# A change to a kernel

A Trainium2 kernel in Tile. Each change is traced through the code before it is run; then its result is given, and at the end why.

## The reference

~~~python
import numpy as np
import jax
import jax.numpy as jnp
def _softmax(x, axis=-1):
    return jax.nn.softmax(x, axis=axis)
def _gelu(x):
    return jax.nn.gelu(x, approximate=True)
def _silu(x):
    return jax.nn.silu(x)
def _sigmoid(x):
    return jax.nn.sigmoid(x)
def _layernorm(x, axis=-1, eps=1e-5):
    m = jnp.mean(x, axis=axis, keepdims=True)
    v = jnp.var(x, axis=axis, keepdims=True)
    return (x - m) / jnp.sqrt(v + eps)
def _scatter_add(tgt, idx, src, axis=0):
    return tgt.at[idx].add(src)
def _segment_sum(src, seg, n):
    return jax.ops.segment_sum(src, seg, n)
kernel_name = 'mk_conv_preact_d1_conv_nchw256_345500'
def setup_inputs(seed: int = 0):
    np.random.seed(seed)
    _w = jnp.asarray
    def _rec_inputs():
        import jax
        import jax.numpy as jnp
        _gk = jax.random.key(seed)
        x = -0.0005153 + 1.001 * jax.random.normal(jax.random.fold_in(_gk, 1), (16, 256, 28, 28), jnp.float32)
        return x
    x = _rec_inputs()
    def _L0_conv_setup():
        import jax, jax.numpy as jnp
        import numpy as np
        EPS = 1e-05
        def amm_conv3x3(x, centroids, w_sub, stride=1):
            B = x.shape[0]
            C, k, s = centroids.shape
            patches = jax.lax.conv_general_dilated_patches(x, (3, 3), (stride, stride), 'SAME')
            Ho, Wo = (patches.shape[2], patches.shape[3])
            p = patches.reshape(B, C, s, Ho * Wo).transpose(0, 3, 1, 2)
            d = jnp.sum(p * p, axis=-1)[..., None] - 2.0 * jnp.einsum('bncs,cks->bnck', p, centroids) + jnp.sum(centroids * centroids, axis=-1)[None, None]
            attn = jax.nn.softmax(-d, axis=-1)
            lut = jnp.einsum('cks,cso->cko', centroids, w_sub)
            out = jnp.einsum('bnck,cko->bno', attn, lut)
            return out.transpose(0, 2, 1).reshape(B, -1, Ho, Wo)
        def bn_inference(x, gamma, beta, mean, var):
            inv = gamma * jax.lax.rsqrt(var + EPS)
            return x * inv[None, :, None, None] + (beta - mean * inv)[None, :, None, None]
        def se_layer(x, w1, b1, w2, b2):
            s = jnp.mean(x, axis=(2, 3))
            s = jax.nn.relu(s @ w1 + b1)
            s = jax.nn.sigmoid(s @ w2 + b2)
            return x * s[:, :, None, None]
        key = jax.random.key(seed)
        ks = jax.random.split(key, 8)
        B, C, H, W = (16, 256, 28, 28)
        k, s, red = (16, 9, 16)
        return {'x': jax.random.normal(ks[0], (B, C, H, W), jnp.float32), 'centroids1': jax.random.normal(ks[1], (C, k, s), jnp.float32), 'wsub1': jax.random.normal(ks[2], (C, s, C), jnp.float32) * 0.05, 'bn1_gamma': jnp.ones((C,), jnp.float32), 'bn1_beta': jnp.zeros((C,), jnp.float32), 'bn1_mean': jax.random.normal(ks[3], (C,), jnp.float32), 'bn1_var': jax.random.uniform(ks[4], (C,), jnp.float32), 'centroids2': jax.random.normal(ks[5], (C, k, s), jnp.float32), 'wsub2': jax.random.normal(ks[6], (C, s, C), jnp.float32) * 0.05, 'bn2_gamma': jnp.ones((C,), jnp.float32), 'bn2_beta': jnp.zeros((C,), jnp.float32), 'bn2_mean': jax.random.normal(jax.random.fold_in(key, 10), (C,), jnp.float32), 'bn2_var': jax.random.uniform(jax.random.fold_in(key, 11), (C,), jnp.float32), 'se_w1': jax.random.normal(ks[7], (C, C // red), jnp.float32) * 0.1, 'se_b1': jnp.zeros((C // red,), jnp.float32), 'se_w2': jax.random.normal(jax.random.fold_in(key, 12), (C // red, C), jnp.float32) * 0.1, 'se_b2': jnp.zeros((C,), jnp.float32)}
    _L0_conv_all = _L0_conv_setup()
    _L0_conv_in = {k: v for k, v in _L0_conv_all.items() if k in ('centroids1', 'wsub1', 'bn1_gamma', 'bn1_beta', 'bn1_mean', 'bn1_var', 'centroids2', 'wsub2', 'bn2_gamma', 'bn2_beta', 'bn2_mean', 'bn2_var', 'se_w1', 'se_b1', 'se_w2', 'se_b2', )}
    del _L0_conv_all
    return {
        "x": x,
        "L0_conv_centroids1": _L0_conv_in["centroids1"],
        "L0_conv_wsub1": _L0_conv_in["wsub1"],
        "L0_conv_bn1_gamma": _L0_conv_in["bn1_gamma"],
        "L0_conv_bn1_beta": _L0_conv_in["bn1_beta"],
        "L0_conv_bn1_mean": _L0_conv_in["bn1_mean"],
        "L0_conv_bn1_var": _L0_conv_in["bn1_var"],
        "L0_conv_centroids2": _L0_conv_in["centroids2"],
        "L0_conv_wsub2": _L0_conv_in["wsub2"],
        "L0_conv_bn2_gamma": _L0_conv_in["bn2_gamma"],
        "L0_conv_bn2_beta": _L0_conv_in["bn2_beta"],
        "L0_conv_bn2_mean": _L0_conv_in["bn2_mean"],
        "L0_conv_bn2_var": _L0_conv_in["bn2_var"],
        "L0_conv_se_w1": _L0_conv_in["se_w1"],
        "L0_conv_se_b1": _L0_conv_in["se_b1"],
        "L0_conv_se_w2": _L0_conv_in["se_w2"],
        "L0_conv_se_b2": _L0_conv_in["se_b2"],
    }
def reference(x, L0_conv_centroids1, L0_conv_wsub1, L0_conv_bn1_gamma, L0_conv_bn1_beta, L0_conv_bn1_mean, L0_conv_bn1_var, L0_conv_centroids2, L0_conv_wsub2, L0_conv_bn2_gamma, L0_conv_bn2_beta, L0_conv_bn2_mean, L0_conv_bn2_var, L0_conv_se_w1, L0_conv_se_b1, L0_conv_se_w2, L0_conv_se_b2):
    import jax
    import jax.numpy as jnp
    def _L0_conv_ref(x, centroids1, wsub1, bn1_gamma, bn1_beta, bn1_mean, bn1_var, centroids2, wsub2, bn2_gamma, bn2_beta, bn2_mean, bn2_var, se_w1, se_b1, se_w2, se_b2):
        import jax, jax.numpy as jnp
        import numpy as np
        EPS = 1e-05
        def amm_conv3x3(x, centroids, w_sub, stride=1):
            B = x.shape[0]
            C, k, s = centroids.shape
            patches = jax.lax.conv_general_dilated_patches(x, (3, 3), (stride, stride), 'SAME')
            Ho, Wo = (patches.shape[2], patches.shape[3])
            p = patches.reshape(B, C, s, Ho * Wo).transpose(0, 3, 1, 2)
            d = jnp.sum(p * p, axis=-1)[..., None] - 2.0 * jnp.einsum('bncs,cks->bnck', p, centroids) + jnp.sum(centroids * centroids, axis=-1)[None, None]
            attn = jax.nn.softmax(-d, axis=-1)
            lut = jnp.einsum('cks,cso->cko', centroids, w_sub)
            out = jnp.einsum('bnck,cko->bno', attn, lut)
            return out.transpose(0, 2, 1).reshape(B, -1, Ho, Wo)
        def bn_inference(x, gamma, beta, mean, var):
            inv = gamma * jax.lax.rsqrt(var + EPS)
            return x * inv[None, :, None, None] + (beta - mean * inv)[None, :, None, None]
        def se_layer(x, w1, b1, w2, b2):
            s = jnp.mean(x, axis=(2, 3))
            s = jax.nn.relu(s @ w1 + b1)
            s = jax.nn.sigmoid(s @ w2 + b2)
            return x * s[:, :, None, None]
        out = amm_conv3x3(x, centroids1, wsub1, stride=1)
        out = jax.nn.relu(bn_inference(out, bn1_gamma, bn1_beta, bn1_mean, bn1_var))
        out = amm_conv3x3(out, centroids2, wsub2, stride=1)
        out = bn_inference(out, bn2_gamma, bn2_beta, bn2_mean, bn2_var)
        out = se_layer(out, se_w1, se_b1, se_w2, se_b2)
        return jax.nn.relu(out + x)
    def _gn(v, G=32, eps=1e-5):
        B_, C_, H_, W_ = v.shape
        g = v.reshape(B_, G, C_ // G, H_, W_)
        m = jnp.mean(g, axis=(2, 3, 4), keepdims=True)
        s = jnp.var(g, axis=(2, 3, 4), keepdims=True)
        return ((g - m) / jnp.sqrt(s + eps)).reshape(v.shape)
    def _ln_c(v, eps=1e-6):
        m = jnp.mean(v, axis=1, keepdims=True)
        s = jnp.var(v, axis=1, keepdims=True)
        return (v - m) / jnp.sqrt(s + eps)
    def _ln_t(v, eps=1e-5):
        m = jnp.mean(v, axis=-1, keepdims=True)
        s = jnp.var(v, axis=-1, keepdims=True)
        return (v - m) / jnp.sqrt(s + eps)
    def _to_tokens(v):
        B_, C_, H_, W_ = v.shape
        return v.reshape(B_, C_, H_ * W_).transpose(0, 2, 1)
    def _from_tokens(t, like):
        B_, C_, H_, W_ = like.shape
        return t.transpose(0, 2, 1).reshape(B_, C_, H_, W_)
    x = x + _L0_conv_ref(_gn(x), L0_conv_centroids1, L0_conv_wsub1, L0_conv_bn1_gamma, L0_conv_bn1_beta, L0_conv_bn1_mean, L0_conv_bn1_var, L0_conv_centroids2, L0_conv_wsub2, L0_conv_bn2_gamma, L0_conv_bn2_beta, L0_conv_bn2_mean, L0_conv_bn2_var, L0_conv_se_w1, L0_conv_se_b1, L0_conv_se_w2, L0_conv_se_b2)
    return x
~~~

## The kernel

This version passes the check below. Parts that the changes do not touch are left out, as marked.

~~~python
from contextlib import ExitStack
import concourse.bass as bass
import concourse.tile as tile
from concourse import mybir
from concourse.masks import make_block_diagonal
from concourse._compat import with_exitstack
F32 = mybir.dt.float32
AF = mybir.ActivationFunctionType
ALU = mybir.AluOpType
AX = mybir.AxisListType
PSUM = bass.MemoryType.PSUM
DRAM = bass.MemoryType.DRAM
P = 128
H = W = 28
HW = H * W
NPAD = (H + 2) * W
K = 16
NCH = 2
NRT = 128
NT = NRT // 4
NQ = NT // 4
NLT = NQ * 9 // 4
ROWS = 9 * NCH
GN_EPS = 1e-5
BN_EPS = 1e-5
S_MIN, S_MAX = 1e-26, 1e32
ONE = ROWS
MROW = ONE + 1
SUM = 9
PXT = ((0, 384), (384, 400))
MAXED = (0, 4)
REACH = 5.0
SHIFT = (0.0, 35.0)
def chan(rt, j):
    return rt + NRT * j
def prow(j, s):
    return 9 * j + 3 * (s % 3) + s // 3
def ctile(i, t):
    return (i + t) % 4
def places():
    first = [chan(rt, j) for m in MAXED for rt in range(16 * m, 16 * m + 16) for j in range(NCH)]
    return first + [c for c in range(NCH * NRT) if c not in first]
# ... lines 43 to 62 left out
):
    nc = tc.nc
    B, C, _ = x.shape
    NB = C // P
    RED = se_w1.shape[1]
    const = ctx.enter_context(tc.tile_pool(name="const", bufs=1))
    dram = ctx.enter_context(tc.tile_pool(name="dram", bufs=1, space=DRAM))
    drot = ctx.enter_context(tc.tile_pool(name="drot", bufs=3, space=DRAM))
    small = ctx.enter_context(tc.tile_pool(name="small", bufs=3))
    p_acc = ctx.enter_context(tc.tile_pool(name="p_acc", bufs=1, space=PSUM))
    p_ring = ctx.enter_context(tc.tile_pool(name="p_ring", bufs=1, space=PSUM))
    gmat = const.tile([P, P], F32, name="gmat")
    make_block_diagonal(nc, gmat, 8)
    ctx.enter_context(tc.manual_schedule())
    ring = [p_ring.tile([P, 2, 512], F32, name=f"pair{i}") for i in range(3)]
    turn = [0]
    def pair():
        turn[0] += 1
        return ring[turn[0] % 3]
    def bank():
        return pair()[:, 0]
    def spare():
        return ring[(turn[0] + 1) % 3][:, 1]
    def view(t, off, dims):
        return bass.AP(t.tensor, t.offset + off, [list(d) for d in dims])
    d_pat = [dram.tile([NRT * ROWS, HW], F32, name=f"pat{i}") for i in range(4)]
    nc.scalar.preload_act_table_set("natural_log_exp_and_others")
    xpool = ctx.enter_context(tc.tile_pool(name="xpool", bufs=2))
    xs = {}
    def load_x(b, xb):
        t = xpool.tile([P, NB, HW], F32, tag="xt", name="xt")
        nc.gpsimd.dma_start(t, xb.rearrange("(b p) n -> p b n", p=P))
        xs[b] = t
    load_x(0, x[0])
    pts = [const.tile([P, 4, 400], F32, name=f"pt{i}") for i in range(4)]
    pms = [const.tile([P, 4, 400], F32, name=f"pm{i}") for i in range(2)]
    for t in pts + pms:
        nc.sync.dma_start(t[ONE::32], view(consts, 0, [[0, 4], [0, 4], [1, 400]]))
    def load(ap, name):
        t = const.tile(list(ap.shape), F32, name=name)
        nc.sync.dma_start(t, ap)
        return t
    vecs = load(vec, "vecs")
    nhalf_sb = load(nhalf, "nhalf_sb")
    mones_sb = const.tile([P, 2, 32], F32, name="mones_sb")
    nc.sync.dma_start(mones_sb, mones.rearrange("l p m -> p l m"))
    c2_sb = const.tile([P, NB, K * 9], F32, name="c2_sb")
    nc.sync.dma_start(c2_sb, cent2.rearrange("(b p) m -> p b m", p=P))
    hpool = ctx.enter_context(tc.tile_pool(name="hpool", bufs=1))
    sort_sb = hpool.tile([P, NB * HW], F32, tag="y", name="sort_sb")
# ... lines 113 to 117 left out
    wd = [load(wd1, "wd0"), const.tile([P, NT, 32], F32, name="wd1")]
    cw = [load(cw1, "cw0"), load(cw2, "cw1")]
    ws = [const.tile([P, NLT, C], F32, name=f"ws{l}") for l in range(2)]
    nc.gpsimd.memset(wd[1], 0.0)
    w1_sb = const.tile([P, NB, RED], F32, name="w1_sb")
    nc.sync.dma_start(w1_sb, se_w1.rearrange("(b p) r -> p b r", p=P))
    w2_sb = load(se_w2, "w2_sb")
    b1_sb = const.tile([RED, 1], F32, name="b1_sb")
    nc.sync.dma_start(b1_sb, se_b1.rearrange("(p o) -> p o", o=1))
    ims = [const.tile([P, NB, NPAD], F32, name=f"im{l}") for l in range(2)]
    sides = {dx: const.tile([P, NB, NPAD], F32, name=f"side{dx}") for dx in (0, 2)}
    def rows(t):
        return t.rearrange("p b (r w) -> p b r w", w=W)
    for t in ims + list(sides.values()):
        nc.vector.memset(rows(t)[:, :, 0 :: H + 1], 0.0)
    for dx, col in ((0, 0), (2, W - 1)):
        nc.vector.memset(rows(sides[dx])[:, :, 1 : H + 1, col : col + 1], 0.0)
    nc.vector.tensor_scalar_mul(gmat, gmat, 1.0 / 8.0)
    mhalf = const.tile([P, NB], F32, name="mhalf")
    nc.vector.memset(mhalf, -0.5)
    ones_sq = const.tile([P, P], F32, name="ones_sq")
# ... lines 139 to 141 left out
    mxs = [const.tile([P, 4, 32], F32, name=f"mx{i}") for i in range(2)]
    for t in mxs:
        nc.vector.memset(t, 0.0)
    totals = [const.tile([P, 13 * 8], F32, name=f"total{i}") for i in range(2)]
    for t in totals:
        nc.gpsimd.memset(t, 0.0)
    nb2_sb = const.tile([P, NB], F32, name="nb2_sb")
    nc.vector.tensor_scalar_mul(nb2_sb, vecs[:, :, 8], -1.0)
    def rsqrt(dst, src, eps, n):
        t = small.tile([P, n], F32, name="rs_t")
        nc.gpsimd.tensor_scalar(t, src, eps, None, op0=ALU.add)
        nc.gpsimd.tensor_tensor(dst, t, mhalf[:, :n], ALU.pow)
    bn = []
    def bn_setup():
        for l in range(2):
            ga, be, mu, va = (vecs[:, :, 4 * l + i] for i in range(4))
            sc = const.tile([P, NB], F32, name=f"bnsc{l}")
            sh = const.tile([P, NB], F32, name=f"bnsh{l}")
            rsqrt(sc, va, BN_EPS, NB)
            nc.vector.tensor_mul(sc, sc, ga)
            nc.vector.tensor_mul(sh, mu, sc)
            nc.vector.tensor_sub(sh, be, sh)
            bn.append((sc, sh))
    def scratch(n):
        return kpool.tile([P, 13, 64], F32, tag="k", name="scratch").rearrange("p i m -> p (i m)")[:, :n]
    def sort_channels():
        sc, sh = bn[0]
        key = small.tile([P, NB], F32, name="key")
        pos = scratch(NB * K * 9)
        nc.vector.tensor_scalar_max(pos, c2_sb.rearrange("p b m -> p (b m)"), 0.0)
        sums = small.tile([P, NB * K], F32, name="sums")
        nc.vector.tensor_reduce(sums, pos.rearrange("p (m s) -> p m s", s=9), axis=AX.X, op=ALU.add)
        nc.vector.tensor_reduce(key, sums.rearrange("p (b k) -> p b k", k=K), axis=AX.X, op=ALU.max)
        t = small.tile([P, NB], F32, name="key_t")
        nc.vector.tensor_scalar_mul(t, sc, -1.0)
        nc.vector.tensor_max(t, t, sc)
        nc.vector.scalar_tensor_tensor(t, t, REACH, sh, op0=ALU.mult, op1=ALU.add)
        nc.vector.tensor_mul(key, key, t)
        ps = bank()
        for b in range(NB):
            dg = scratch(P)
            nc.vector.tensor_scalar_mul(dg, ident, key[:, b : b + 1])
            nc.tensor.matmul(ps[:, b * P : (b + 1) * P], lhsT=ones_sq, rhs=dg, start=True, stop=True)
        row = tpool.tile([P, 832], F32, tag="z", name="row")[:, :C]
        nc.vector.tensor_copy(row, ps[:, :C])
        own = small.tile([P, NB], F32, name="key_own")
        rank = small.tile([P, NB], F32, name="rank")
        for b in range(NB):
            dg = scratch(P)
            nc.vector.tensor_mul(dg, row[:, b * P : (b + 1) * P], ident)
            nc.vector.tensor_reduce(own[:, b : b + 1], dg, axis=AX.X, op=ALU.add)
            gt = scratch(C)
            eq = scratch(C)
            nc.vector.tensor_scalar(gt, row, own[:, b : b + 1], None, op0=ALU.is_gt)
            nc.vector.tensor_scalar(eq, row, own[:, b : b + 1], None, op0=ALU.is_equal)
            nc.vector.tensor_mul(eq, eq, earlier[:, b])
            nc.vector.tensor_add(gt, gt, eq)
            nc.vector.tensor_reduce(rank[:, b : b + 1], gt, axis=AX.X, op=ALU.add)
            nc.vector.tensor_scalar(perm[:, b], ranks, rank[:, b : b + 1], None, op0=ALU.is_equal)
    def sort_bn():
        both = small.tile([P, NB, 2], F32, name="bn_both")
        for i in range(2):
            nc.vector.tensor_copy(both[:, :, i], bn[0][i])
        ps = bank()
        for v in range(NB):
            for b in range(NB):
                nc.tensor.matmul(
                    ps[:, 2 * v : 2 * v + 2], lhsT=perm[:, b, v * P : (v + 1) * P], rhs=both[:, b],
                    start=(b == 0), stop=(b == NB - 1),
                )
        for i in range(2):
            nc.vector.tensor_copy(bn[0][i], ps[:, i : 2 * NB : 2])
    PART = 384
    def part_of(ap, i):
        t = tpool.tile([P, 832], F32, tag="z", name="part")[:, : NB * PART].rearrange("p (b m) -> p b m", b=NB)
        nc.sync.dma_start(t, ap[:, i * PART : (i + 1) * PART].rearrange("(b p) m -> p b m", p=P))
        return t
    def sort_ws1(i):
        t = part_of(ws1, i)
        for j in range(PART // P):
            ps = bank()
            for b in range(NB):
                nc.tensor.matmul(
                    ps[:, :C], lhsT=t[:, b, j * P : (j + 1) * P], rhs=perm[:, b], start=(b == 0), stop=(b == NB - 1)
                )
            nc.scalar.copy(ws[0][:, i * PART // P + j], ps[:, :C])
    d_c2 = [dram.tile([C, K * 9], F32, name=f"dc2{i}") for i in range(2)]
    d_ws2 = dram.tile([C, 9 * C], F32, name="dws2")
    def by_position(ps, rhs, m):
        for v in range(NB):
            for b in range(NB):
                nc.tensor.matmul(
                    ps[:, v, :m], lhsT=perm[:, b, v * P : (v + 1) * P], rhs=rhs[:, b], start=(b == 0), stop=(b == NB - 1)
                )
    def sort_c2():
        ps = pair()
        by_position(ps, c2_sb, K * 9)
        for i in range(2):
            t = scratch(NB * K * 9).rearrange("p (b m) -> p b m", b=NB)
            if i == 0:
                nc.scalar.copy(t, ps[:, :, : K * 9])
            else:
                nc.scalar.copy(
                    t.rearrange("p b (s k) -> p b s k", k=K), ps[:, :, : K * 9].rearrange("p b (k s) -> p b s k", s=9)
                )
            nc.scalar.dma_start(view(d_c2[i], 0, [[K * 9, P], [P * K * 9, NB], [1, K * 9]]), t)
    def sort_ws2(i):
        t = part_of(wsub2, i)
        ps = pair()
        by_position(ps, t, PART)
        r = tpool.tile([P, 832], F32, tag="z", name="part")[:, : NB * PART].rearrange("p (b m) -> p b m", b=NB)
        nc.scalar.copy(r, ps[:, :, :PART])
        nc.scalar.dma_start(view(d_ws2, i * PART, [[9 * C, P], [P * 9 * C, NB], [1, PART]]), r)
    def place_wd2(j, s):
        m = K * 9
        nc.sync.dma_start(
            wd[1][prow(j, s) :: 32, :, K * j : K * j + K],
            view(d_c2[1], NRT * j * m + s * K, [[m, 4], [4 * m, NT], [1, K]]),
        )
    def place_cw2(c, t, j):
        i, m = (c - t) % 4, K * 9
        p = 32 * c + K * j
        nc.sync.dma_start(
            cw[1][p : p + K, t::4, K * j : K * j + 9],
            view(d_c2[0], (NRT * j + 4 * t + i) * m, [[9, K], [16 * m, NQ], [1, 9]]),
        )
    def place_ws2(i, t, j):
        p = 32 * i + 16 * t + 8 * j
        nc.sync.dma_start(
            ws[1][p : p + 8, : 2 * NQ],
            view(d_ws2, (NRT * j + 4 * t + i) * 9 * C, [[C, 8], [8 * 9 * C, 2 * NQ], [1, C]]),
        )
    def place_tail(i, j):
        nc.sync.dma_start(
            ws[1][32 * i + j : 32 * i + 32 : 2, 2 * NQ :],
            view(d_ws2, (NRT * j + i) * 9 * C + 8 * C, [[4 * 9 * C, 16], [64 * 9 * C, NQ // 4], [1, C]]),
        )
    def setup_codes(l):
        wf = wd[l].rearrange("p t m -> p (t m)")
        for c0 in range(0, NT * 32, 256):
            sq = tpool.tile([P, 832], F32, tag="z", name="sq")
            nc.gpsimd.tensor_tensor(sq[:, :256], wf[:, c0 : c0 + 256], wf[:, c0 : c0 + 256], ALU.mult)
            ps = bank()
            nc.tensor.matmul(ps[:, :256], lhsT=nhalf_sb, rhs=sq[:, :256], start=True, stop=True)
            nc.vector.tensor_add(wf[:, c0 : c0 + 256], wf[:, c0 : c0 + 256], ps[:, :256])
        nc.vector.tensor_add(wd[l], wd[l], mones_sb[:, l].unsqueeze(1).to_broadcast([P, NT, 32]))
    tpool = ctx.enter_context(tc.tile_pool(name="tpool", bufs=3))
    epool = ctx.enter_context(tc.tile_pool(name="epool", bufs=2))
    npool = ctx.enter_context(tc.tile_pool(name="npool", bufs=2))
    kpool = ctx.enter_context(tc.tile_pool(name="kpool", bufs=3))
    qpool = ctx.enter_context(tc.tile_pool(name="qpool", bufs=3))
    spool = ctx.enter_context(tc.tile_pool(name="spool", bufs=2))
    gst = {}
    nrm = {}
    def gn_stats(b, k):
        if k == 0:
            gst[b] = small.tile([P, NB, 2], F32, name="gn_mv")
        st = small.tile([P, 2, 6], F32, name="gn_st")
        for i in range(2):
            nc.vector.bn_stats(st[:, i, :], xs[b][:, k, i * (HW // 2) : (i + 1) * (HW // 2)])
        nc.vector.bn_aggr(gst[b][:, k, :], st)
    def gn_mean(b):
        mv = gst[b]
        ps = spare()[:, : 2 * NB]
        nc.tensor.matmul(ps, lhsT=gmat, rhs=mv.rearrange("p b t -> p (b t)"), start=True, stop=True)
        gm = small.tile([P, NB, 2], F32, name="gn_gm", bufs=6)
        nc.scalar.copy(gm.rearrange("p b t -> p (b t)"), ps)
        dv = small.tile([P, NB], F32, name="gn_dv")
        nc.gpsimd.tensor_sub(dv, mv[:, :, 0], gm[:, :, 0])
        nc.gpsimd.tensor_mul(dv, dv, dv)
        gst[b] = gm, dv
    def gn_var(b):
        gm, dv = gst.pop(b)
        ps = spare()[:, :NB]
        nc.tensor.matmul(ps, lhsT=gmat, rhs=dv, start=True, stop=True)
        var = small.tile([P, NB], F32, name="gn_var")
        nc.scalar.copy(var, ps)
        nc.gpsimd.tensor_add(var, var, gm[:, :, 1])
        rstd = small.tile([P, NB], F32, name="gn_rstd", bufs=6)
        rsqrt(rstd, var, GN_EPS, NB)
        nb = small.tile([P, NB], F32, name="gn_nb", bufs=6)
        nc.gpsimd.tensor_mul(nb, gm[:, :, 0], rstd)
        nc.gpsimd.tensor_scalar(nb, nb, -1.0, None, op0=ALU.mult)
        nrm[b] = rstd, nb
    def gn_apply(b, k):
        rstd, nb = nrm[b]
        nc.scalar.activation(
            ims[0][:, k, W : W + HW], xs[b][:, k], AF.Identity, bias=nb[:, k : k + 1], scale=rstd[:, k : k + 1]
        )
        if k == NB - 1:
            xs.pop(b)
    def shift(l, dx, k):
        img, to = rows(ims[l])[:, k, 1 : H + 1], rows(sides[dx])[:, k, 1 : H + 1]
        if dx == 0:
            nc.scalar.copy(to[:, :, 1:W], img[:, :, 0 : W - 1])
        else:
            nc.scalar.copy(to[:, :, 0 : W - 1], img[:, :, 1:W])
    STEPS = [(dx, k, h) for dx in (1, 0, 2) for k in range(NB) for h in range(2)]
    def to_pat(l, i, pat):
        dx, k, h = STEPS[i]
        p0, n = P // 2 * h, P // 2
        v = (ims[l] if dx == 1 else sides[dx])[p0 : p0 + n, k]
        nc.scalar.dma_start(
            view(pat, (ROWS * p0 + 9 * k + 3 * dx) * HW, [[ROWS * HW, n], [HW, 3], [1, HW]]),
            bass.AP(v.tensor, v.offset, [list(v.ap[0]), [W, 3], [1, HW]]),
        )
    ys = {}
    se = {}
    def se_hidden(b):
        _, ysum = ys[b]
        ps = spare()[:, :1]
        n = 0
        for k in range(NB):
            for i in range(2):
                nc.tensor.matmul(
                    ps[0:RED], lhsT=w1_sb[:, k, :], rhs=ysum[:, k, i : i + 1],
                    start=(n == 0), stop=(n == 2 * NB - 1),
                )
                n += 1
        hid = small.tile([RED, 1], F32, name="se_hid")
        nc.scalar.activation(hid, ps[0:RED], AF.Relu, bias=b1_sb, scale=1.0 / HW)
        se[b] = hid
    def se_gate(b):
        hid = se.pop(b)
        ps = spare()[:, :NB]
        for k in range(NB):
            nc.tensor.matmul(
                ps[:, k : k + 1], lhsT=w2_sb[:, k * P : (k + 1) * P], rhs=hid, start=True, stop=True
            )
        gt = small.tile([P, NB], F32, name="se_gt")
# ... lines 372 to 376 left out
    def se_scale(b):
        gt = se[b]
        nc.vector.tensor_scalar_add(gt, gt, 1.0)
        nc.vector.reciprocal(gt, gt)
        se[b] = gt
    def half(k, i):
        return slice(None), k, slice(i * (HW // 2), (i + 1) * (HW // 2))
    def gate(b, k, i):
        gt, nb = se[b], nrm[b][1]
        y = ys[b][0][half(k, i)]
        nc.scalar.activation(y, y, AF.Identity, bias=nb[:, k : k + 1], scale=gt[:, k : k + 1])
    def finish(b, k, i):
        y, xt = ys[b][0][half(k, i)], xs[b][half(k, i)]
        rstd, _ = nrm[b]
        nc.vector.scalar_tensor_tensor(y, xt, rstd[:, k : k + 1], y, op0=ALU.mult, op1=ALU.add)
    def relu(b, k, i):
        y = ys[b][0][half(k, i)]
        nc.scalar.activation(y, y, AF.Relu)
    def residual(b, k, i):
        y = ys[b][0][half(k, i)]
        nc.gpsimd.tensor_add(y, y, xs[b][half(k, i)])
    def store(b, ob):
        nc.gpsimd.dma_start(ob.rearrange("(b p) n -> p b n", p=P), ys.pop(b)[0])
        for d in (se, nrm, xs):
            d.pop(b)
    loads = {True: 0, False: 0}
    def patches(u):
        (px, n), mx = u["px"], u["maxed"]
        tiles = pms if mx else pts
        pt = tiles[loads[mx] % len(tiles)]
        u["mx"] = mxs[loads[mx] % 2]
        loads[mx] += 1
        for i in range(4):
            nc.sync.dma_start(
                pt[32 * i : 32 * i + ROWS, :, :n],
                view(u["pat"], (16 * u["m"] + i) * ROWS * HW + px, [[HW, ROWS], [4 * ROWS * HW, 4], [1, n]]),
            )
        u["pt"] = pt
    def logits(u, rows):
        l, n = u["l"], u["px"][1]
        ps = [pair(), pair()]
        for t in range(4):
            for i in range(4):
                c = 32 * ctile(i, t)
                nc.tensor.matmul(
                    ps[t // 2][c : c + 32, t % 2, :n],
                    lhsT=wd[l][32 * i : 32 * i + rows, 4 * u["m"] + t, :],
                    rhs=u["pt"][32 * i : 32 * i + rows, t, :n],
                    start=True, stop=True,
                )
        return ps
    def blocks(u):
        return (u["px"][1] + 31) // 32
    def a_logits(u):
        u["lg"] = logits(u, ONE + 1)
    def a_turn(u):
        nb = blocks(u)
        u["z"] = []
        for ps in u.pop("lg"):
            z = tpool.tile([P, 832], F32, tag="z", name="z")
            nc.vector.transpose(z[:, : 64 * nb].rearrange("p (t m) -> p t m", t=2), ps[:, :, : 32 * nb])
            u["z"].append(z)
    def a_max(u, v):
        nb = blocks(u)
        nc.vector.tensor_reduce(
            u["mx"][:, 2 * v : 2 * v + 2].rearrange("p t (j b) -> p t b j", j=2)[:, :, :nb],
            u["z"].pop(0)[:, : 64 * nb].rearrange("p (t b j k) -> p t b j k", t=2, j=2, k=K),
            axis=AX.X, op=ALU.max,
        )
    def m_turn(u):
        mt = small.tile([P, 4, 32], F32, name="mt")
        nc.vector.transpose(mt.rearrange("p a b -> p (a b)"), u["mx"].rearrange("p a b -> p (a b)"))
        u["mt"] = mt
    def m_out(u):
        d = drot.tile([4 * 256, 32], F32, tag="dm", name="dm")
        for p0, n in ((0, P), (P, 96)):
            nc.scalar.dma_start(view(d, 32 * p0, [[32, n], [256 * 32, 4], [1, 32]]), u["mt"][:n])
        u["dm"] = d
    def m_in(u):
        n = u["px"][1]
        for j in range(NCH):
            nc.scalar.dma_start(
                u["pt"][MROW + j :: 32, :, :n],
                view(u["dm"], j * 512, [[1024, 4], [256 * 32 + 1024, 4], [1, n]]),
            )
    def b_logits(u):
        u["lg"] = logits(u, MROW + NCH if u["maxed"] else ONE + 1)
    def b_exp(u):
        n = u["px"][1]
        u["e"] = []
        for ps in u.pop("lg"):
            e = epool.tile([P, 2, 400], F32, tag="e", name="e")
            nc.scalar.activation(e[:, :, :n], ps[:, :, :n], AF.Exp, scale=2.0)
            u["e"].append(e)
# ... lines 471 to 483 left out
    def b_turn(u):
        nb = blocks(u)
        nt = npool.tile([P, 13, 4, 32], F32, tag="nt", name="nt")
        for v, ps in enumerate(u.pop("nm")):
            nc.vector.transpose(
                nt[:, :nb, 2 * v : 2 * v + 2].rearrange("p b t r -> p t b r"),
                ps[:, :, : 32 * nb].rearrange("p t (b r) -> p t b r", r=32),
            )
        rc = small.tile([P, 104], F32, name="rc")
        u["nt"] = nt[:, :nb].rearrange("p b t (j r) -> p (b t j) r", j=2)
        nc.vector.reciprocal(rc[:, : 8 * nb], u["nt"][:, :, SUM])
        u["rc"] = rc[:, : 8 * nb]
    tails = {}
    def c_scale(u):
        nb, m = blocks(u), u["m"]
        key = u["key"], m // 4
        nt, rc = u.pop("nt"), u.pop("rc")
        q = kpool.tile([P, 13, 64], F32, tag="k", name="k")
# ... lines 502 to 505 left out
        if m % 4 == 0:
            tails[key] = spool.tile([P, 13, 32], F32, tag="tail", name="tail")
# ... lines 508 to 515 left out
    def c_turn(u):
        nb, m = blocks(u), u["m"]
        q = qpool.tile([P, 2, 416], F32, tag="q", name="q")
        nc.vector.transpose(
            q[:, :, : 32 * nb].rearrange("p h (b r) -> p h b r", r=32),
            u.pop("k")[:, :nb].rearrange("p b (h r) -> p h b r", h=2),
        )
        u["q"] = [q[:, 0], q[:, 1]]
        if m % 4 == 3:
            q = spool.tile([P, 416], F32, tag="qt", name="qt")
            nc.vector.transpose(q[:, : 32 * nb], tails.pop((u["key"], m // 4))[:, :nb].rearrange("p b r -> p (b r)"))
            u["q"].append(q)
    accs = {}
    def c_look(u, o, h):
        l, m, n = u["l"], u["m"], u["px"][1]
        key = u["key"], o
        first, last = (m, h) == (0, 0), (m, h) == (NQ - 1, 2)
        if first:
            accs[key] = p_acc.tile([P, 512], F32, tag=f"acc{o}", name=f"acc{o}")
        nc.tensor.matmul(
            accs[key][:, :n], lhsT=ws[l][:, 2 * m + h if h < 2 else 2 * NQ + m // 4, o * P : (o + 1) * P],
            rhs=u["q"][h][:, :n], start=first, stop=last,
        )
        if last:
            evacuate(u, o, accs.pop(key))
    def evacuate(u, o, acc):
        l, b, pi = u["l"], u["b"], u["pi"]
        px, n = u["px"]
        sc, sh = bn[l]
        if l == 0:
            nc.scalar.activation(
                ims[1][:, o, W + px : W + px + n], acc[:, :n], AF.Relu,
                bias=sh[:, o : o + 1], scale=sc[:, o : o + 1],
            )
        else:
            if b not in ys:
                y = hpool.tile([P, NB, HW], F32, tag="y", name="y")
                ysum = small.tile([P, NB, 2], F32, name="ysum")
                ys[b] = y, ysum
            y, ysum = ys[b]
            nc.scalar.activation(
                y[:, o, px : px + n], acc[:, :n], AF.Identity,
                bias=sh[:, o : o + 1], scale=sc[:, o : o + 1], accum_out=ysum[:, o, pi : pi + 1],
            )
    LC = 3
    LOOKS = [(m, o, h) for m in range(NQ) for o in range(2) for h in range(3 if m % 4 == 3 else 2)]
    LOGITS, EXP, LOOK_A, NUM, TURN, SMALL, LOOK_B, MAX, LOOK_C, TURN_BACK, REST = range(11)
    class Plan:
        def __init__(self, step, lead, lb):
            self.step = step
            self.lead = lead
            self.lb = lb
            self.ns = len(PXT) * NQ * step
            self.end = self.ns + LC * step
            self.jobs = {}
            self.tiles = []
        def at(self, slot, pos, f, *a):
            self.jobs.setdefault((slot, pos), []).append((f, a))
        def emit(self):
            for n0, of in self.tiles:
                slots = [n0 + (LC + q) * self.step for q in range(NQ)]
                more = [2 if (s, MAX) in self.jobs else 0 for s in slots]
                k, room = 0, len(LOOKS) - sum(more)
                for q, s in enumerate(slots):
                    n = (q + 1) * room // NQ - q * room // NQ + more[q]
                    for i, (m, o, h) in enumerate(LOOKS[k : k + n]):
                        self.at(s, LOOK_A if i < n // 2 + n % 2 - more[q] // 2 else LOOK_B if i < n - more[q] else LOOK_C, c_look, of[m], o, h)
                    k += n
            for key in sorted(self.jobs):
                for f, a in self.jobs[key]:
                    f(*a)
        def stage(self, l, b, pat, s0, maxed):
            at = self.at
            for pi, px in enumerate(PXT):
                n0 = s0 + pi * NQ * self.step
                of = []
                for m in range(NQ):
                    s = n0 + m * self.step
                    u = {"l": l, "b": b, "pi": pi, "px": px, "pat": pat, "key": (l, b, pi), "m": m, "maxed": m in maxed}
                    of.append(u)
                    if m in maxed:
                        a = s - self.lb
                        at(a - self.lead + 1, REST, patches, u)
                        at(a, MAX, a_logits, u)
                        at(a, MAX, a_turn, u)
                        at(a + 1, TURN_BACK, a_max, u, 0)
                        at(a + 2, TURN_BACK, a_max, u, 1)
                        at(a + 2, TURN_BACK, m_turn, u)
                        at(a + 3, TURN, m_out, u)
                        at(a + 4, TURN, m_in, u)
                    else:
                        at(s - self.lead, REST, patches, u)
                    at(s, LOGITS, b_logits, u)
                    at(s, EXP, b_exp, u)
                    at(s, NUM, b_num, u)
                    at(s, TURN, b_turn, u)
                    at(s, TURN, c_scale, u)
                    at(s + 1, TURN_BACK, c_turn, u)
                self.tiles.append((n0, of))
        def prep(self, l, pat, t, pace):
            for i, dx in enumerate((0, 2)):
                for k in range(NB):
                    self.at(t + i, REST, shift, l, dx, k)
            for i in range(len(STEPS)):
                self.at(t + i // pace, REST, to_pat, l, i, pat)
        def norm(self, b, t):
            self.at(t, REST, gn_stats, b, 0)
            self.at(t + 2, REST, gn_stats, b, 1)
            self.at(t + 4, SMALL, gn_mean, b)
            self.at(t + 5, SMALL, gn_var, b)
            self.at(t + 6, REST, gn_apply, b, 0)
            self.at(t + 7, REST, gn_apply, b, 1)
        def close(self, b, ob, te, pace):
            self.at(te, SMALL, se_hidden, b)
            self.at(te + 1, SMALL, se_gate, b)
            self.at(te + 1, REST, se_scale, b)
            for n, (k, i) in enumerate((k, i) for k in range(NB) for i in range(2)):
                self.at(te + 2 + n // 2, REST, gate, b, k, i)
                self.at(te + 3 + n // pace, REST, finish, b, k, i)
                self.at(te + 4 + n // pace, REST, relu, b, k, i)
                self.at(te + 5 + n // pace, REST, residual, b, k, i)
            self.at(te + 5 + 3 // pace, REST, store, b, ob)
    NS = len(PXT) * NQ
    stages = [(0, 0)]
    for b in range(B):
        if b + 1 < B:
            stages.append((0, b + 1))
        stages.append((1, b))
    def pat_of(l, b):
        return d_pat[2 * l + b % 2]
    for k in range(NB):
        gn_stats(0, k)
    gn_mean(0)
    gn_var(0)
    for k in range(NB):
        gn_apply(0, k)
    for i, (dx, k, h) in enumerate(STEPS):
        if dx != 1 and h == 0:
            shift(0, dx, k)
        to_pat(0, i, d_pat[0])
    setup_codes(0)
    bn_setup()
    sort_channels()
    sort_bn()
    plan = Plan(1, 3, 6)
    for si, (l, b) in enumerate(stages):
        t = si * NS
        plan.stage(l, b, pat_of(l, b), t, () if l == 0 else MAXED)
        if l == 0 and b == 1:
            plan.at(-4, REST, load_x, b, x[b])
            plan.norm(b, -3)
            plan.prep(0, pat_of(0, b), 5, 2)
        elif l == 0 and b > 1:
            t0 = t - 2 * NS
            plan.at(t0, REST, load_x, b, x[b])
            plan.norm(b, t0 + 3)
            plan.prep(0, pat_of(0, b), t0 + 12, 1)
        if l == 1:
            near = b in (0, B - 1)
            plan.prep(1, pat_of(1, b), t - NS + (LC if near else 0), 3 if near else 2)
            plan.at(t + NS, REST, load_x, b, x[b])
            plan.close(b, out[b], t + NS + LC, 1 if b < B - 2 else 2)
    for i in range(NLT * P // PART):
        plan.at(i // 3, REST, sort_ws1, i)
    plan.at(3, REST, sort_c2)
    for i in range(9 * C // PART):
        plan.at(4 + i, REST, sort_ws2, i)
    moves = [(place_wd2, j, s) for j in range(NCH) for s in range(9)]
    moves += [(place_cw2, i, t, j) for j in range(NCH) for i in range(4) for t in range(4)]
    moves += [(place_ws2, i, t, j) for j in range(NCH) for i in range(4) for t in range(2)]
    moves += [(place_tail, i, j) for j in range(NCH) for i in range(4)]
    for i, (f, *a) in enumerate(moves):
        plan.at(6 + i // 4, REST, f, *a)
    plan.at(20, REST, setup_codes, 1)
    plan.emit()
    good = small.tile([P, 2], F32, name="good")
    for i, lim in enumerate((S_MAX, 1.0 / S_MIN)):
        t = small.tile([P, 1], F32, name="ext")
        nc.vector.tensor_reduce(t, totals[i], axis=AX.X, op=ALU.max)
        nc.vector.tensor_scalar(good[:, i : i + 1], t, lim, None, op0=ALU.is_le)
    ps = bank()
    nc.tensor.matmul(ps[0:1, 0:2], lhsT=ones_sq[:, 0:1], rhs=good, start=True, stop=True)
    count = small.tile([1, 1], F32, name="count")
    nc.vector.tensor_reduce(count, ps[0:1, 0:2], axis=AX.X, op=ALU.add)
    bad = small.tile([1, 1], mybir.dt.int32, name="bad")
    nc.vector.tensor_scalar(bad, count, -1.0, 2.0 * P, op0=ALU.mult, op1=ALU.add)
    flag = nc.values_load(bad[0:1, 0:1])
    with tc.If(flag > 0):
        with tc.For_i(0, B) as bi:
            load_x("g", x[bass.ds(bi, 1)].rearrange("o c n -> (o c) n"))
            plan = Plan(8, 3, 6)
            plan.norm("g", 0)
            plan.prep(0, d_pat[0], 8, 1)
            s0 = 32
            plan.stage(0, "g", d_pat[0], s0, range(NQ))
            plan.prep(1, d_pat[2], s0 + plan.end, 1)
            s1 = s0 + plan.end + 24
            plan.stage(1, "g", d_pat[2], s1, range(NQ))
            plan.at(s1 + plan.end - 4, REST, load_x, "g", x[bass.ds(bi, 1)].rearrange("o c n -> (o c) n"))
            plan.close("g", out[bass.ds(bi, 1)].rearrange("o c n -> (o c) n"), s1 + plan.end, 1)
            plan.emit()
_NAMES = ("L0_conv_centroids1", "L0_conv_centroids2"), ("L0_conv_wsub1", "L0_conv_wsub2")
def _lay_out(inputs):
# ... lines 719 to 723 left out
    for l in range(2):
        cent, wsub = f(_NAMES[0][l]), f(_NAMES[1][l])
        wd = np.zeros((P, NT, 32), np.float32)
        cw = np.zeros((P, NT, 32), np.float32)
        ws = np.zeros((P, NLT, ch), np.float32)
        for rt in range(NRT):
            t, i = divmod(rt, 4)
# ... lines 731 to 751 left out
    arrays["in_sorting"] = np.concatenate([np.eye(P, dtype=np.float32), earlier[:P], earlier[P:], np.tile(ranks, (P, 1))], 1)
# ... lines 753 to 767 left out
def kernel(**inputs):
# ... lines 769 to 774 left out
    args = [nc.dram_tensor(n, a.shape, _mybir.dt.from_np(a.dtype), kind="ExternalInput").ap() for n, a in arrays.items()]
    flat = arrays["in_x"].shape
    args.append(nc.dram_tensor("out_0_dram", flat, _mybir.dt.float32, kind="ExternalOutput").ap())
# ... lines 778 to 782 left out
~~~

## The check

Each version is built for the chip and then run in the instruction-level simulator with its race detector on. The run must end, and the outputs must be finite and agree with the reference within bounds. A version can fail by a data race, a semaphore race, a deadlock, NaN or inf, wrong values, a read of memory that it has not written, or a refusal by the build. The simulator fills memory that was never written with NaN and refuses most reads of bytes that still belong to an earlier tile. Tile gives a tile its slot at its first write; tiles of one tag take their slots in the order in which the code first writes them, while other ready work may be reordered; a deadlock over slots is found when the kernel is built. The race detector takes semaphore waits and drains, with what follows from them, as order. Queue order serves between TensorE's matmuls and transposes, except in the row-tile case below; on another engine it does not order a compute instruction's write after an earlier compute instruction's read, whatever the distance. It also counts as data races, when nothing orders them, two engines on one PSUM bank and 32-partition quadrant, reads included; two matmuls from different row tiles of one tiling mode into one bank and quadrant; and two Pool instructions in which different Q7 cores both read or both write the same 16 partitions, the cores being counted from each operand's start partition. A wait on an engine's compute instruction covers its earlier compute instructions. Most reads of SBUF or PSUM bytes last written under another tensor's name are refused, padding included.

## Change 1, to the kernel above

~~~diff
--- before.py
+++ after.py
@@ -94,9 +94,8 @@
         nc.gpsimd.dma_start(t, xb.rearrange("(b p) n -> p b n", p=P))
         xs[b] = t
     load_x(0, x[0])
-    pts = [const.tile([P, 4, 400], F32, name=f"pt{i}") for i in range(4)]
-    pms = [const.tile([P, 4, 400], F32, name=f"pm{i}") for i in range(2)]
-    for t in pts + pms:
+    pts = [const.tile([P, 4, 400], F32, name=f"pt{i}") for i in range(6)]
+    for t in pts:
         nc.sync.dma_start(t[ONE::32], view(consts, 0, [[0, 4], [0, 4], [1, 400]]))
     def load(ap, name):
         t = const.tile(list(ap.shape), F32, name=name)
@@ -212,19 +211,24 @@
         for i in range(2):
             nc.vector.tensor_copy(bn[0][i], ps[:, i : 2 * NB : 2])
     PART = 384
-    def part_of(ap, i):
+    parts = {}
+    def load_part(ap, i):
         t = tpool.tile([P, 832], F32, tag="z", name="part")[:, : NB * PART].rearrange("p (b m) -> p b m", b=NB)
         nc.sync.dma_start(t, ap[:, i * PART : (i + 1) * PART].rearrange("(b p) m -> p b m", p=P))
-        return t
+        parts[i] = t
     def sort_ws1(i):
-        t = part_of(ws1, i)
+        t = parts.pop(i)
         for j in range(PART // P):
             ps = bank()
             for b in range(NB):
                 nc.tensor.matmul(
                     ps[:, :C], lhsT=t[:, b, j * P : (j + 1) * P], rhs=perm[:, b], start=(b == 0), stop=(b == NB - 1)
                 )
-            nc.scalar.copy(ws[0][:, i * PART // P + j], ps[:, :C])
+            w = ws[0][:, i * PART // P + j]
+            if j == 1:
+                nc.vector.tensor_copy(w, ps[:, :C])
+            else:
+                nc.scalar.copy(w, ps[:, :C])
     d_c2 = [dram.tile([C, K * 9], F32, name=f"dc2{i}") for i in range(2)]
     d_ws2 = dram.tile([C, 9 * C], F32, name="dws2")
     def by_position(ps, rhs, m):
@@ -246,7 +250,7 @@
                 )
             nc.scalar.dma_start(view(d_c2[i], 0, [[K * 9, P], [P * K * 9, NB], [1, K * 9]]), t)
     def sort_ws2(i):
-        t = part_of(wsub2, i)
+        t = parts.pop(i)
         ps = pair()
         by_position(ps, t, PART)
         r = tpool.tile([P, 832], F32, tag="z", name="part")[:, : NB * PART].rearrange("p (b m) -> p b m", b=NB)
@@ -276,14 +280,21 @@
             ws[1][32 * i + j : 32 * i + 32 : 2, 2 * NQ :],
             view(d_ws2, (NRT * j + i) * 9 * C + 8 * C, [[4 * 9 * C, 16], [64 * 9 * C, NQ // 4], [1, C]]),
         )
+    squares = []
+    def square_codes(l):
+        wf = wd[l].rearrange("p t m -> p (t m)")
+        for c0 in range(0, NT * 32, 384):
+            n = min(384, NT * 32 - c0)
+            sq = tpool.tile([P, 832], F32, tag="z", name="sq")[:, :n]
+            nc.gpsimd.tensor_tensor(sq, wf[:, c0 : c0 + n], wf[:, c0 : c0 + n], ALU.mult)
+            squares.append((c0, n, sq))
     def setup_codes(l):
         wf = wd[l].rearrange("p t m -> p (t m)")
-        for c0 in range(0, NT * 32, 256):
-            sq = tpool.tile([P, 832], F32, tag="z", name="sq")
-            nc.gpsimd.tensor_tensor(sq[:, :256], wf[:, c0 : c0 + 256], wf[:, c0 : c0 + 256], ALU.mult)
+        for c0, n, sq in squares:
             ps = bank()
-            nc.tensor.matmul(ps[:, :256], lhsT=nhalf_sb, rhs=sq[:, :256], start=True, stop=True)
-            nc.vector.tensor_add(wf[:, c0 : c0 + 256], wf[:, c0 : c0 + 256], ps[:, :256])
+            nc.tensor.matmul(ps[:, :n], lhsT=nhalf_sb, rhs=sq, start=True, stop=True)
+            nc.vector.tensor_add(wf[:, c0 : c0 + n], wf[:, c0 : c0 + n], ps[:, :n])
+        squares.clear()
         nc.vector.tensor_add(wd[l], wd[l], mones_sb[:, l].unsqueeze(1).to_broadcast([P, NT, 32]))
     tpool = ctx.enter_context(tc.tile_pool(name="tpool", bufs=3))
     epool = ctx.enter_context(tc.tile_pool(name="epool", bufs=2))
@@ -337,13 +348,13 @@
         else:
             nc.scalar.copy(to[:, :, 0 : W - 1], img[:, :, 1:W])
     STEPS = [(dx, k, h) for dx in (1, 0, 2) for k in range(NB) for h in range(2)]
-    def to_pat(l, i, pat):
+    def to_pat(l, i, pat, px=0, n=HW):
         dx, k, h = STEPS[i]
-        p0, n = P // 2 * h, P // 2
-        v = (ims[l] if dx == 1 else sides[dx])[p0 : p0 + n, k]
+        p0, m = P // 2 * h, P // 2
+        v = (ims[l] if dx == 1 else sides[dx])[p0 : p0 + m, k, px:]
         nc.scalar.dma_start(
-            view(pat, (ROWS * p0 + 9 * k + 3 * dx) * HW, [[ROWS * HW, n], [HW, 3], [1, HW]]),
-            bass.AP(v.tensor, v.offset, [list(v.ap[0]), [W, 3], [1, HW]]),
+            view(pat, (ROWS * p0 + 9 * k + 3 * dx) * HW + px, [[ROWS * HW, m], [HW, 3], [1, n]]),
+            bass.AP(v.tensor, v.offset, [list(v.ap[0]), [W, 3], [1, n]]),
         )
     ys = {}
     se = {}
@@ -399,13 +410,13 @@
         nc.gpsimd.dma_start(ob.rearrange("(b p) n -> p b n", p=P), ys.pop(b)[0])
         for d in (se, nrm, xs):
             d.pop(b)
-    loads = {True: 0, False: 0}
-    def patches(u):
-        (px, n), mx = u["px"], u["maxed"]
-        tiles = pms if mx else pts
-        pt = tiles[loads[mx] % len(tiles)]
-        u["mx"] = mxs[loads[mx] % 2]
-        loads[mx] += 1
+    maxed = [0]
+    def patches(u, tile):
+        px, n = u["px"]
+        pt = pts[tile]
+        if u["maxed"]:
+            u["mx"] = mxs[maxed[0] % 2]
+            maxed[0] += 1
         for i in range(4):
             nc.sync.dma_start(
                 pt[32 * i : 32 * i + ROWS, :, :n],
@@ -559,7 +570,7 @@
             )
     LC = 3
     LOOKS = [(m, o, h) for m in range(NQ) for o in range(2) for h in range(3 if m % 4 == 3 else 2)]
-    LOGITS, EXP, LOOK_A, NUM, TURN, SMALL, LOOK_B, MAX, LOOK_C, TURN_BACK, REST = range(11)
+    LOGITS, EXP, LOOK_A, NUM, TURN, SMALL, LOOK_B, MAX, LOOK_C, TURN_BACK, LOAD, REST = range(12)
     class Plan:
         def __init__(self, step, lead, lb):
             self.step = step
@@ -569,9 +580,16 @@
             self.end = self.ns + LC * step
             self.jobs = {}
             self.tiles = []
+            self.loads = []
         def at(self, slot, pos, f, *a):
             self.jobs.setdefault((slot, pos), []).append((f, a))
         def emit(self):
+            free = [-99] * len(pts)
+            for slot, last, u in sorted(self.loads, key=lambda v: v[:2]):
+                tile = free.index(min(free))
+                assert free[tile] <= slot
+                free[tile] = last
+                self.at(slot, LOAD, patches, u, tile)
             for n0, of in self.tiles:
                 slots = [n0 + (LC + q) * self.step for q in range(NQ)]
                 more = [2 if (s, MAX) in self.jobs else 0 for s in slots]
@@ -595,7 +613,7 @@
                     of.append(u)
                     if m in maxed:
                         a = s - self.lb
-                        at(a - self.lead + 1, REST, patches, u)
+                        self.loads.append((a - self.lead, s, u))
                         at(a, MAX, a_logits, u)
                         at(a, MAX, a_turn, u)
                         at(a + 1, TURN_BACK, a_max, u, 0)
@@ -604,7 +622,7 @@
                         at(a + 3, TURN, m_out, u)
                         at(a + 4, TURN, m_in, u)
                     else:
-                        at(s - self.lead, REST, patches, u)
+                        self.loads.append((s - self.lead, s, u))
                     at(s, LOGITS, b_logits, u)
                     at(s, EXP, b_exp, u)
                     at(s, NUM, b_num, u)
@@ -612,19 +630,26 @@
                     at(s, TURN, c_scale, u)
                     at(s + 1, TURN_BACK, c_turn, u)
                 self.tiles.append((n0, of))
-        def prep(self, l, pat, t, pace):
+        def prep(self, l, pat, t):
+            for i, dx in enumerate((0, 2)):
+                for k in range(NB):
+                    self.at(t + 4 * i + 2 + k, REST, shift, l, dx, k)
+            for i in range(len(STEPS)):
+                self.at(t + i, REST, to_pat, l, i, pat)
+        def prep_near(self, l, pat, t, slots, t2, slots2):
             for i, dx in enumerate((0, 2)):
                 for k in range(NB):
                     self.at(t + i, REST, shift, l, dx, k)
             for i in range(len(STEPS)):
-                self.at(t + i // pace, REST, to_pat, l, i, pat)
+                self.at(t + i * slots // len(STEPS), REST, to_pat, l, i, pat, *PXT[0])
+                self.at(t2 + i * slots2 // len(STEPS), REST, to_pat, l, i, pat, *PXT[1])
         def norm(self, b, t):
             self.at(t, REST, gn_stats, b, 0)
-            self.at(t + 2, REST, gn_stats, b, 1)
-            self.at(t + 4, SMALL, gn_mean, b)
-            self.at(t + 5, SMALL, gn_var, b)
-            self.at(t + 6, REST, gn_apply, b, 0)
-            self.at(t + 7, REST, gn_apply, b, 1)
+            self.at(t + 1, REST, gn_stats, b, 1)
+            self.at(t + 2, SMALL, gn_mean, b)
+            self.at(t + 3, SMALL, gn_var, b)
+            self.at(t + 4, REST, gn_apply, b, 0)
+            self.at(t + 5, REST, gn_apply, b, 1)
         def close(self, b, ob, te, pace):
             self.at(te, SMALL, se_hidden, b)
             self.at(te + 1, SMALL, se_gate, b)
@@ -652,7 +677,8 @@
     for i, (dx, k, h) in enumerate(STEPS):
         if dx != 1 and h == 0:
             shift(0, dx, k)
-        to_pat(0, i, d_pat[0])
+        to_pat(0, i, d_pat[0], *PXT[0])
+    square_codes(0)
     setup_codes(0)
     bn_setup()
     sort_channels()
@@ -661,32 +687,41 @@
     for si, (l, b) in enumerate(stages):
         t = si * NS
         plan.stage(l, b, pat_of(l, b), t, () if l == 0 else MAXED)
-        if l == 0 and b == 1:
-            plan.at(-4, REST, load_x, b, x[b])
-            plan.norm(b, -3)
-            plan.prep(0, pat_of(0, b), 5, 2)
-        elif l == 0 and b > 1:
-            t0 = t - 2 * NS
-            plan.at(t0, REST, load_x, b, x[b])
-            plan.norm(b, t0 + 3)
-            plan.prep(0, pat_of(0, b), t0 + 12, 1)
+        if l == 0 and b >= 1:
+            n0 = -3 if b == 1 else t - 2 * NS - 3
+            plan.at(n0 - 2, REST, load_x, b, x[b])
+            plan.norm(b, n0)
+            plan.prep(0, pat_of(0, b), {1: 1, 2: 32, 3: 56}.get(b, t - 2 * NS + 3))
         if l == 1:
-            near = b in (0, B - 1)
-            plan.prep(1, pat_of(1, b), t - NS + (LC if near else 0), 3 if near else 2)
+            if b in (0, B - 1):
+                t0 = t - NS + LC
+                plan.prep_near(1, pat_of(1, b), t0, 5, t0 + 4, 3 if b == 0 else 8)
+            else:
+                plan.prep(1, pat_of(1, b), 44 if b == 1 else t - 2 * NS + LC + 1)
             plan.at(t + NS, REST, load_x, b, x[b])
             plan.close(b, out[b], t + NS + LC, 1 if b < B - 2 else 2)
-    for i in range(NLT * P // PART):
-        plan.at(i // 3, REST, sort_ws1, i)
+    for i in range(len(STEPS)):
+        plan.at(i // 3, REST, to_pat, 0, i, d_pat[0], *PXT[1])
+    n1 = NLT * P // PART
+    for i in range(n1):
+        if i < 2:
+            plan.at(-6, REST, load_part, ws1, i)
+            plan.at(-1, REST, sort_ws1, i)
+        else:
+            plan.at((i - 2) * 3 // 4 - 1, REST, load_part, ws1, i)
+            plan.at((i - 2) * 3 // 4, (LOOK_A, LOOK_B)[i % 2], sort_ws1, i)
     plan.at(3, REST, sort_c2)
     for i in range(9 * C // PART):
+        plan.at(3 + i, REST, load_part, wsub2, i)
         plan.at(4 + i, REST, sort_ws2, i)
     moves = [(place_wd2, j, s) for j in range(NCH) for s in range(9)]
     moves += [(place_cw2, i, t, j) for j in range(NCH) for i in range(4) for t in range(4)]
     moves += [(place_ws2, i, t, j) for j in range(NCH) for i in range(4) for t in range(2)]
     moves += [(place_tail, i, j) for j in range(NCH) for i in range(4)]
     for i, (f, *a) in enumerate(moves):
-        plan.at(6 + i // 4, REST, f, *a)
-    plan.at(20, REST, setup_codes, 1)
+        plan.at(6 + i // 3, REST, f, *a)
+    plan.at(14, REST, square_codes, 1)
+    plan.at(15, REST, setup_codes, 1)
     plan.emit()
     good = small.tile([P, 2], F32, name="good")
     for i, lim in enumerate((S_MAX, 1.0 / S_MIN)):
@@ -705,10 +740,10 @@
             load_x("g", x[bass.ds(bi, 1)].rearrange("o c n -> (o c) n"))
             plan = Plan(8, 3, 6)
             plan.norm("g", 0)
-            plan.prep(0, d_pat[0], 8, 1)
+            plan.prep(0, d_pat[0], 8)
             s0 = 32
             plan.stage(0, "g", d_pat[0], s0, range(NQ))
-            plan.prep(1, d_pat[2], s0 + plan.end, 1)
+            plan.prep(1, d_pat[2], s0 + plan.end)
             s1 = s0 + plan.end + 24
             plan.stage(1, "g", d_pat[2], s1, range(NQ))
             plan.at(s1 + plan.end - 4, REST, load_x, "g", x[bass.ds(bi, 1)].rearrange("o c n -> (o c) n"))
~~~

### Trace

1. Hunks in order.
- `pts` grows to 6 and `pms` goes; `t[ONE::32]` is still filled for all.
- `part_of` becomes `load_part`/`parts` (tag `z`, 3 slots). `sort_ws1` evacuates `j == 1` on Vector.
- `setup_codes` is split into `square_codes` (three `z` tiles held) and the adds.
- `to_pat` gets `px, n`. `patches` takes a tile index.
- Position `LOAD` = 10 is put before `REST` = 11. `Plan.loads` is allocated in `emit`.
- Maxed loads move from `a - lead + 1, REST` to `a - lead, LOAD`.
- `prep` is respaced, `prep_near` is new, `norm` is tightened, and the schedule of layers, sorts and moves is retimed.

2. Does the `pts` pool suffice, and can the assert fire? A normal unit holds its tile over [s-3, s], a maxed one over [s-9, s]. With step 1, at slot x the live tiles, the new ones included, have s in x+1..x+3, plus maxed units up to x+9, spaced 4 apart. The worst cases are x+1, x+2, x+3, x+5, x+9, or x+1, x+2, x+3, x+4, x+8: five. `free.index(min(free))` therefore finds one with `free[tile] <= slot`. Size is unchanged at 6 tiles of 1600 floats.

3. Are the constant rows right in merged tiles? Patch loads write rows 0..17 of each 32; `ONE` = 18 stays from the initial DMA. `m_in` writes rows 19 and 20. A normal unit reads `ONE + 1` = 19 rows, so rows 19 and 20 left by a maxed unit are outside `[: rows]`. A maxed second pass reads 21 rows, written by its own `m_in` at a+4 = s-2. Closed.

4. Do the keys of `parts` collide? NLT = 18, so n1 = 6. ws1 loads sit at -6, -6, -1, -1, 0, 1 and sorts at -1, -1, 0, 0, 1, 2. wsub2 loads begin at slot 3, after the last ws1 pop at slot 2. At slot -1 the two sorts are registered before loads 2 and 3. At slot 4, `sort_ws2(0)` is registered before load 1. At most two parts plus one `r` are live, within three slots.

5. Do the three held `sq` tiles deadlock? The chunks are 384, 384, 256. For l = 0, `setup_codes(0)` follows at once. For l = 1 they are held from slot 14 REST to slot 15 REST. The printed `z` users in between are none: wsub2 sorts end at slot 9 and the first `a_turn` is at 26. `b_num` and `c_scale` are partly left out and nothing is assumed of them. The squares precede all adds, but the chunks are disjoint. A matmul of 384 fp32 columns fits one bank; the Trainium skill's PSUM page allows 512.

6. Are the moves in time? There are 18+32+16+8 = 74 moves, three per slot. `place_wd2` ends at slot 6+17//3 = 11, before 14. `place_cw2` ends at 22 and the tail at 30, before stage (1,0) at 32. `sort_c2` at 3 precedes slot 6. Closed.

7. Are image 0's second pixels still intact when written late? Steps 0..2 run at slot 0, 3..5 at slot 1, 6..8 at 2, 9..11 at 3. `gn_apply(1, 0)` runs at slot 1 and overwrites `ims[0]` block 0, read by steps 0 and 1 at slot 0. `gn_apply(1, 1)` at slot 2 follows step 3 at slot 1. The image 1 shifts come at 3, 4 and 7, 8. `sides[0]` is last read at 2 and `sides[2]` at 3. The first px = 384 load is at 8-3 = 5. It holds.

8. Ordinary `prep` calls share `sides`. They start at 1 (l0 b1), 32 (l0 b2), 44 (l1 b1), 56, 68, 83, 100, and so on, at least 12 apart. Each uses `sides` over T+2..T+11, so there is no overlap. For l1 b1 the last step 11 is at slot 55 REST, while the maxed m = 0 load for t = 64 is at 64-6-3 = 55 LOAD, earlier. Does it miss data? m = 0 reads rt 0..15, and step 11 has h = 1, rt 64..127. Step 10 (h = 0) is at 54. The m = 4 load is at 59. This case closes by one slot.

9. The same question for `prep_near`, b = 0. `stages` is (0,0), (0,1), (1,0), so t = 2*16 = 32 and t0 = 32-16+3 = 19. The evacuation of (0,0) ends at slot 8+3+7 = 18, so the shifts at 19 and 20 see whole data. PXT[0] writes are at `t + i * slots // len(STEPS)` = 19 + i*5//12:
- i = 0..2 at 19
- i = 3, 4 at 20
- i = 5..7 at 21
- i = 8, 9 at 22
- i = 10 (50//12 = 4) and i = 11 at 23.

All of these are at `REST`.

10. The first maxed load of (1,0): s = 32, a = 32-6 = 26, `self.loads.append((a - self.lead, s, u))` gives slot 23, placed at `LOAD`. `for key in sorted(self.jobs)` emits (23, 10) before (23, 11). So `patches` for m = 0, px 0..383 is issued before `to_pat(1, 10, ...)`.

11. Does step 10 write anything that load reads? STEPS[10] = (dx 2, k 1, h 0): p0 = 0, partitions 0..63, rows 9*1+3*2 = 15..17 of each 18-row group, pixels 0..383. The load reads `(16 * m + i) * ROWS * HW + px` with `[HW, ROWS]`, `[4 * ROWS * HW, 4]`, so rt 0..15, all 18 rows. Rows 15..17 of rt 0..15 are included.

12. Did anything write those bytes before? The tile is `pat_of(1, 0)` = `d_pat[2]`. Its writers before slot 23 are steps 0..9 of this same prep. The preps of layer 0 use `d_pat[0]` and `d_pat[1]`. No memset or earlier image touches `d_pat[2]`. Dependencies follow the order of the code, so Tile sees a read followed by a later write and makes the write wait. Nothing makes the read see it. The old form loaded at 24 REST after steps at 19+11//3 = 22, so the margin was lost here. The read therefore takes never-written DRAM, certain on every schedule. Left alone, the NaN would pass through `a_logits`.

13. Remaining places. b = 15: t = 496, t0 = 483, load at 487 and step 10 at 487 have the same order; there it would read image 13's rows, which is wrong data. PXT[1] of b = 0 is written at 23..25, and its first load is at 40-9 = 31, fine. In the `For_i` plan, `prep(1, d_pat[2], s0 + plan.end)` ends 11 slots on, while the first load is at s1-9 = 15 slots on. `sort_ws1` with Vector and Scalar uses different ring tiles for adjacent j, hence different banks.

14. Weighing: the one certain fault is the slot 23 load of `d_pat[2]` ahead of step 10. It is met in the main plan at image 0 of layer 2, before the stale case of image 15. The forecast is a read of memory never written, with NaN as its alternative appearance.

Verdict before the run: it reads memory that it has not written, or goes out of bounds (chance of passing: 4 in 100).

### Result

The version produced NaN or inf.

~~~text
NonfiniteError: pat2_84 has 4608 nan elements, 16.666666666666664%
~~~

## Trying a fix

Steps 10 to 12 found this. One of the four loads holds 18 * 4 * 384 = 27648 elements; step 10's three missing rows make 3 * 4 * 384 = 4608, a sixth, as the message says. The writes must end before slot 23, which also mends image 15 (step 13).

~~~diff
--- before.py
+++ after.py
@@ -696,5 +696,5 @@
             if b in (0, B - 1):
                 t0 = t - NS + LC
-                plan.prep_near(1, pat_of(1, b), t0, 5, t0 + 4, 3 if b == 0 else 8)
+                plan.prep_near(1, pat_of(1, b), t0, 4, t0 + 4, 3 if b == 0 else 8)
             else:
                 plan.prep(1, pat_of(1, b), 44 if b == 1 else t - 2 * NS + LC + 1)
~~~

With four slots, three writes fall in each of 19 to 22, so the load at slot 23 follows them all. Shifts at 19 and 20 still precede steps 4 and 8, now at 20 and 21. For image 15 the writes end at 486, before 487. No tile or space is added. The remaining risk is a second fault behind the NaN, in the retimed sorts, the held `z` tiles or left-out lines; the printed schedule shows none. Chance of passing: 84 in 100.

The patched version passed the check.

The run confirms the cure in the simulator; the patched version was not run on a chip. All writes of pixels 0 to 383 now come before the load in the code, so Tile makes the load wait for step 10's write; those of `PXT[1]` still come at 23 to 25, and the load does not read them. The patch gives up the five-slot spread, and the shared call mends image 15 too. "The writes must end before slot 23" is too strong: step 11 writes partitions 64..127, first needed by the m = 4 load at slot 27. Only step 10 had to move.

## Why change 1 failed

The order in which `emit` calls the jobs fixes which writes a read can see: a write emitted later waits for the read and never supplies it. The sort on (slot, position) sets that order, so `LOAD` precedes `REST` within one slot. A chip would be harmed: it would compute with whatever the DRAM rows held before the write.

The trace in hindsight. Steps 9 to 12 decided it, and they hold. The even steps 0 to 8 had landed when the load ran, and the odd ones write partitions that it does not read, so step 10 alone was missing. Step 5 left open what the left-out `b_num` and `c_scale` take from tag `z`; the patched version's pass, which includes the build that finds a deadlock over slots, shows that the three held squares find slots. The stale read of image 15 in step 13 never showed by itself, since the run stopped earlier; in the patched version its step 10 falls at 483 + 40//12 = 486, before the load at 487. The verdict named a refused read of unwritten memory; the check reported the same read as NaN, which step 14 had given as its other appearance.

To carry over. When a list scheduler's loads, or the writes that they read, get another slot or position, compare each load's slot and position with those of every write to the bytes it covers, in the tightest stages first. Here the load moved from slot 24 to 23 and step 10 from 22 to 23, so the two slots between them were gone at the first image, and likewise at the last.
